# A change to a kernel

A Trainium2 kernel in raw Bass. Each change is traced through the code before it is run; then its result is given, and at the end why.

## The inputs

From the reference program:

~~~python
kernel_name = 'mk_perceiver_d1_seqx_r4_b6d09a'
~~~

The reference program's inputs, by name, type and shape:

~~~text
x: float32 [1, 128, 512]
ctx_2048: float32 [1, 12544, 512]
L0_xattn_Wq: float32 [512, 2048]
L0_xattn_Wk: float32 [512, 2048]
L0_xattn_Wv: float32 [512, 2048]
L0_xattn_Wo: float32 [2048, 512]
L0_attn_log_decay: float32 [16]
L0_attn_Wq: float32 [512, 512]
L0_attn_Wk: float32 [512, 512]
L0_attn_Wv: float32 [512, 512]
L0_attn_Wo: float32 [512, 512]
L0_attn_Wg1: float32 [512, 32]
L0_attn_Wg2: float32 [32, 512]
L0_attn_norm_w: float32 [512]
L0_ffn_w1: float32 [2048, 512]
L0_ffn_b1: float32 [2048]
L0_ffn_ln_g: float32 [2048]
L0_ffn_ln_b: float32 [2048]
L0_ffn_w2: float32 [512, 2048]
L0_ffn_b2: float32 [512]
~~~

## The kernel

This version passes the check below. Parts that the changes do not touch are left out, as marked.

~~~python
from contextlib import ExitStack
import concourse.bass as bass
from concourse import mybir
P = 128
D = 512
KC = D // P
H = 16
HD = 128
SKV = 12544
CT = 2
CW = CT * P
NCH = SKV // CW
CHW = KC * CW + CT * D
PW = CHW // H
QW = 4 * PW
F = 2048
AH = 16
AHD = D // AH
WP = 16
EPS = 1e-5
NP = H // 2
WIN = 3
RING = 4
BLK = 2 * P
SLOT = 2 * 7 * BLK
LAG = 2
# ... lines 27 to 32 stand in the diff
ALU = mybir.AluOpType
ACT = mybir.ActivationFunctionType
F32 = mybir.dt.float32
F16 = mybir.dt.float16
BF16 = mybir.dt.bfloat16
AX = mybir.AxisListType
def make_steps():
    steps = []
    for r in range(-1, NCH // WIN + 1):
        for e in range(NP):
            a = r * WIN + e * WIN // NP
            lo, hi = max(a, 0), min(a + WIN, NCH)
            if lo < hi:
                steps.append((e, lo, hi - lo))
    return steps
STEPS = make_steps()
NS = len(STEPS)
def user(c, last):
    of = [k for k, (_, a, w) in enumerate(STEPS) if a <= c < a + w]
    return of[-1] if last else of[0]
def make_splits():
    at = [-1 if c == 0 else user(c, False) - 2 if c < RING else user(c - RING, True) + 1 for c in range(NCH)]
    assert all(b - a >= 2 for a, b in zip(at, at[1:])) and all(user(c, False) - at[c] >= 2 for c in range(1, NCH))
    return at
# ... lines 57 to 70 left out
def perceiver_layer(nc, x_d, ctx_d, qk_d, vo_d, aw_d, wg1_d, wg2_d, w12_d, ld_d, normw_d, b1_d,
                    lng_d, lnb_d, b2_d, ident_d, diff_d, mask_d, out_d):
    es = ExitStack()
    with es:
        def sb(name, cols, dt=F32):
            return es.enter_context(nc.sbuf_tensor(name, [P, cols], dt))
        def pb(name, cols):
            return es.enter_context(nc.psum_tensor(name, [P, cols], F32))
# ... lines 79 to 84 stand in the diff
        nring = sb("nring", TRW)
        acc = sb("acc", H * D)
        stage = sb("stage", 8 * BLK)
        prob = sb("prob", 8 * WIN * P)
        pp = sb("pp", 2 * 7 * WIN * P, F16)
        pt = sb("pt", 2 * 2 * 7 * WIN * P, F16)
        part_e = sb("part_e", WIN * P)
        part_u = sb("part_u", WIN * P)
        part_v = sb("part_v", BLK)
        wst = sb("wst", 2 * D)
# ... lines 95 to 100 stand in the diff
        rsum = sb("rsum", H)
        alpha = sb("alpha", H)
        mx = sb("mx", 4)
        rl = sb("rl", 2)
        wabs = sb("wabs", 2 * WP)
        wsc = sb("wsc", 8)
        st = sb("st", 64)
        mhalf = sb("mhalf", AH)
# ... lines 109 to 115 stand in the diff
        ring_vo = bulk[:, VO:VO + NVO * SL]
        aw_q, lnbb = (pt[:, n * 2 * F:(n + 1) * 2 * F].bitcast(F32) for n in range(2))
        b2b, nwb = wst[:, 0:D], wst[:, D:2 * D]
        aw_k, aw_v, aw_o = (nring[:, n * KC * D:(n + 1) * KC * D] for n in range(3))
        xin, x1 = (nring[:, 3 * KC * D + n * D:3 * KC * D + (n + 1) * D] for n in range(2))
# ... lines 121 to 126 left out
        x2 = prob[:, 5 * D:6 * D]
        xt, qt = acc[:, 8 * D:9 * D], acc[:, 9 * D:9 * D + 2 * HD]
        def acc_of(h):
            at = (h + 4) % H * D
            return acc[:, at:at + D]
        def qk_place(i):
            return (i, 1) if i < 10 else ((0, 1, 2, 8, 9, 0)[i - 10], 2 + (i == 15))
        def qk_slot(i):
            n = qk_place(i)[0]
            if n >= 4:
                at = ring_slot((n - 2) // 2) * SLOT // 2
                return (bulk, nring)[n % 2][:, at:at + 2 * D]
            return (acc[:, 0:2 * D], wst[:, :], acc[:, 6 * D:8 * D], acc[:, 14 * D:16 * D])[n]
# ... lines 140 to 150 left out
        GROUP = 4
# ... lines 152 to 156 left out
        def t_moving(k, run, lo, blk, c):
            first, stride, n = run
            at = first * SLOT + ((lo * 7 + blk) * 2 + c) * P
# ... lines 160 to 162 left out
        def t_part(c, lo):
            at = ring_slot(c) * SLOT + lo * 7 * BLK
# ... lines 165 to 167 left out
        def q_part(e, lo, blk=0, n=1):
            at = 2 * TRW + ((e * 2 + lo) * 7 + blk) * BLK
            return bulk16[:, at:at + n * BLK]
        def n_part(c, lo, blk):
            at = ring_slot(c) * SLOT + (lo * 7 + blk) * BLK
            return nring16[:, at:at + BLK]
        ps_s = pb("ps_s", 1024)
        ps_t = pb("ps_t", 1024)
        ps_v = pb("ps_v", 1024)
        ps_w = pb("ps_w", 1024)
        ps_u, ps_a = ps_v[:, 0:D], ps_v[:, D:2 * D]
# ... lines 179 to 181 left out
        def h_turned(n):
            return (ps_t, ps_s)[n // 2][:, (n % 2) * D:(n % 2) * D + D // 2].bitcast(BF16)
        def h_bank(n):
            return (ps_s, ps_t)[n // 2][:, (n % 2) * D:(n % 2 + 1) * D]
# ... lines 186 to 189 left out
        def bank_a(k):
            return ps_s[:, D:D + cols(k)]
        def bank_e(k):
            return ps_s[:, D - cols(k):D]
        def bank_b(k):
            return ps_t[:, D - cols(k):D]
        def bank_d(k):
            return ps_t[:, D:D + cols(k)]
        def row_of(g):
            return (ps_w, ps_v)[g][:, D - BLK:D + BLK]
        def heads_of(k):
            return 2 * STEPS[k][0], 2 * STEPS[k][0] + 1
        def visit(k):
            return sum(e == STEPS[k][0] for e, _, _ in STEPS[:k])
# ... lines 204 to 214 stand in the diff
        in_vo = [sem(f"in_vo{k}") for k in range(NVO)]
        in_ctx = sem("in_ctx")
        in_nt = [sem(f"in_nt{g}") for g in range(2)]
# ... lines 218 to 223 stand in the diff
        in_bc = sem("in_bc")
        half_set = sem("half_set")
        dve = sem("dve")
        lnx = sem("lnx")
# ... lines 228 to 270 left out
        lo_done = sem("lo_done")
# ... lines 272 to 287 left out
        w_abs = sem("w_abs")
        w_sum = sem("w_sum")
        w_all = sem("w_all")
        w_step = sem("w_step")
        w_quant = sem("w_quant")
        dec_p = sem("dec_p")
# ... lines 294 to 300 stand in the diff
        o_cp = sem("o_cp")
        out_mm = sem("out_mm")
        x2_done = sem("x2_done")
        p_mm = sem("p_mm")
# ... lines 305 to 336 left out
        def p_at(k, g, lo=0, blk=0):
# ... lines 338 to 340 left out
        def pp_part(k, lo, blk, n=1):
            at = p_at(k, blk // GROUP, lo, blk % GROUP)
# ... lines 343 to 350 left out
        def nmax_of(k, g, before=0):
            at = (visit(k) - before) % 2 * H + heads_of(k)[g]
# ... lines 353 to 355 left out
        def q_piece(i):
            at = 0 if i % 2 else 2 * BLK
# ... lines 358 to 361 left out
        def _(sp):
            def load_qk(g):
                if g >= 10:
                    sp.wait_ge(qk_mm, (1, 2, 3, 9, 10, 11)[g - 10])
                sp.dma_start(qk_slot(g), qk_d[Q_ORDER[g]]).then_inc(in_qk[qk_place(g)[0]], 16)
            def load_ctx(c):
                if c:
                    sp.wait_ge(ctx_lo, 3 * c)
                for n, blk in enumerate((B11, B12, B21, B22)):
                    sp.dma_start(stage[:, blk * BLK:(blk + 1) * BLK].rearrange("p (c n) -> p c n", c=2),
                                 ctx_d[4 * c + n // 2].rearrange("p (c h n) -> p c h n", c=2, h=2)[:, :, n % 2]).then_inc(in_ctx, 16)
            def turn_n(c):
                sp.wait_ge(ctx_lo, 3 * (c + 1))
                if c >= RING:
                    sp.wait_ge(v4_done, user(c - RING, True) + 1)
                sp.dma_start_transpose(whole_slot(nring16, c).rearrange("p (t q) -> p t q", q=P),
                                       whole_slot(bulk16, c)).then_inc(in_nt[c % 2], 16)
            def turn_p(k, g):
                sp.wait_ge(lo_done, 5 * k + (2, 5)[g])
                if k >= LAG:
                    sp.wait_ge(v4_done, k - 1)
                at, n = p_at(k, g), (8, 6)[g] * cols(k)
                to = pt_at(k) + at
                sp.dma_start_transpose(pt[:, to:to + n].rearrange("p (t q) -> p t q", q=P), pp[:, at:at + n]).then_inc(in_pt[g], 16)
            sp.dma_start(xin0, x_d).then_inc(in_x, 16)
            sp.dma_start(ident[:, :], ident_d).then_inc(in_x, 16)
# ... lines 388 to 390 left out
            for g in range(2, 6):
                load_qk(g)
            load_ctx(1)
# ... lines 394 to 411 stand in the diff
            load_qk(12)
            for k in range(1, NS + 1):
                turn_p(k - 1, 0)
                turn_p(k - 1, 1)
                for c in range(1, NCH):
                    if SPLIT_AT[c] == k - 2:
# ... lines 418 to 433 stand in the diff
                    if SPLIT_AT[c] == k + 2:
                        load_ctx(c)
                if k == 3:
                    load_qk(13)
                    load_qk(14)
                elif k == 4:
                    load_qk(15)
            sp.wait_ge(s4_done, NS)
            sp.wait_ge(in_pt[1], 16 * NS)
            sp.dma_start(diff[:, :], diff_d).then_inc(in_const, 16)
            sp.dma_start(mask[:, :], mask_d).then_inc(in_const, 16)
            sp.dma_start(ld[:, :], ld_d.rearrange("(o n) -> o n", o=1).to_broadcast([P, AH])).then_inc(in_const, 16)
            sp.dma_start(wg1[:, :], wg1_d).then_inc(in_const, 16)
            sp.dma_start(wg2[0:AHD, :], wg2_d).then_inc(in_const, 16)
            for f in range(NVO, NVO + 3):
                load_vo(f)
            sp.wait_ge(v4_done, NS)
            sp.dma_start(aw_q, aw_d[0]).then_inc(in_aw, 16)
            for n, w in enumerate((aw_k, aw_v)):
                load_vo(NVO + 3 + n)
                sp.dma_start(w, aw_d[n + 1]).then_inc(in_aw2[n], 16)
            sp.dma_start(xin, x_d).then_inc(in_xr, 16)
            for f in range(NVO + 5, H):
                load_vo(f)
            sp.dma_start(aw_o, aw_d[3]).then_inc(in_aw2[2], 16)
            for n in range(2):
                sp.wait_ge(out_w[n], 16 * WP)
                sp.dma_start(tern[:, n * WP * D:(n + 1) * WP * D].rearrange("p (n d) -> p n d", d=D),
                             tern_d[n * WP:(n + 1) * WP].rearrange("n p d -> p n d")).then_inc(in_tern, 16)
            for dst, src, n in ((nwb, normw_d, D), (b1b, b1_d, F), (lngb, lng_d, F), (lnbb, lnb_d, F), (b2b, b2_d, D)):
                sp.dma_start(dst, src.rearrange("(o n) -> o n", o=1).to_broadcast([P, n])).then_inc(in_bc, 16)
            sp.wait_ge(res, 1)
            sp.dma_start(out_d, slot(15)).then_inc(stored, 16)
            sp.wait_ge(stored, 16)
        @block.gpsimd
        def _(pool):
# ... lines 470 to 475 left out
            def piece(t, n):
                return t[:, n * BLK:(n + 1) * BLK]
            sums_t = [4]
            def sum_t(j, at):
                pool.wait_ge(in_ctx, 64 * (j + 1))
                pool.wait_ge(s2_done, at + 1)
                for dst, a, b in T_SUMS:
                    nc.gpsimd.tensor_tensor(piece(stage, dst), piece(stage, a), piece(stage, b),
                                            ALU.subtract).then_inc(t_sum, 1)
# ... lines 485 to 487 left out
            def sums(k):
# ... lines 489 to 492 left out
                total = lsum[:, h:h + 2]
                for b, op in ((alpha, ALU.mult), (rsum, ALU.add)):
# ... lines 495 to 497 left out
            for k in range(NS):
                found = prep_at(k + 1)
                if k:
# ... lines 501 to 507 stand in the diff
            rsqrt_guess(2, st[:, 9:10], st[:, 8:9], 1)
            rsqrt_guess(3, st[:, 9:10], st[:, 8:9], 1)
            rsqrt_guess(4, st[:, 9:10], st[:, 8:9], 1)
            rsqrt_guess(5, st[:, 13:14], st[:, 12:13], 1)
        @block.scalar
        def _(act):
            act.wait_ge(ytp, 1)
            nc.scalar.activation(xt[:, :], ps_s[:, 0:D], ACT.Copy).then_inc(ytc, 1)
            def q_copy(ii):
# ... lines 517 to 519 left out
                nc.scalar.activation(qt[:, :], ps_c[:, BLK:2 * BLK], ACT.Copy).then_inc(q_cp, 1)
            def q_out(ii):
                q32_free(act, ii)
                for g, (bank, done) in enumerate(((ps_u, q_even), (ps_a, q_odd))):
                    act.wait_ge(qk_mm, 2 * ii + 1 + g)
                    nc.scalar.activation(q_piece(2 * ii + g), bank[:, :], ACT.Copy, scale=Q_SCALE).then_inc(done, 1)
            def q_hi_blocks(ii, at, n, done):
                act.wait_ge(q_even, ii + 1)
                act.wait_ge(q_odd, ii + 1)
                if at + n == 7:
# ... lines 530 to 532 left out
                nc.scalar.activation(q_part(STEPS[ii][0], 0, at, n), q_blocks(ii)[:, at * BLK:(at + n) * BLK], ACT.Copy).then_inc(done, 1)
            def q_hi_part(ii):
                q_hi_blocks(ii, 0, 7, q_hi)
            def split_hi(k):
# ... lines 537 to 540 left out
                if 0 < c < RING:
                    act.wait_ge(qk_mm, (6, 8, H)[c - 1])
                elif c:
                    turned(act, c - RING)
                nc.scalar.activation(t_part(c, 0), stage[:, 0:7 * BLK], ACT.Copy, scale=CTX_SCALE).then_inc(ctx_hi, 1)
            def exp_head(k, g):
                h = heads_of(k)[g]
                act.wait_ge(nm_done[g], k + 1)
                if k:
                    act.wait_ge(lo_done, 5 * k)
# ... lines 551 to 554 left out
                nc.scalar.activation(prob_of(k, g), scores_of(k, g), ACT.Exp, bias=nmax_of(k, g), scale=EXP_SCALE,
                                     accum_out=total).then_inc(exp_done[g], 1)
            def hi_part(k, blk, n, sums):
# ... lines 558 to 563 left out
                nc.scalar.activation(pp_part(k, 0, blk, n), prob_part(k, blk, n), ACT.Copy, scale=P_SCALE).then_inc(hi_done, 1)
            def value_a(k):
# ... lines 566 to 568 left out
                nc.scalar.activation(val_b, val_a, ACT.Copy).then_inc(va_copied, 1)
            def value_e_u(k):
                act.wait_ge(v5_done, k + 1)
                act.wait_ge(d_done, min(k + 1 + LAG, NS))
                nc.scalar.activation(part_e[:, 0:BLK], val_e, ACT.Copy).then_inc(ve_copied, 1)
# ... lines 574 to 576 left out
                nc.scalar.activation(part_v[:, :], val_b, ACT.Copy).then_inc(vu_copied, 1)
            def first_values(k):
                if k >= 4:
                    act.wait_ge(q_lo, 7 if k < 6 else NP)
                for g in (1, 0):
                    act.wait_ge((v4_done, ve_done)[g], k + 1)
                    nc.scalar.activation(acc_of(heads_of(k)[g]), row_of(g), ACT.Copy).then_inc(acc_done[g], 1)
            def score_a(k):
                act.wait_ge(s1_done, k + 1)
                nc.scalar.activation(bank_b(k), bank_a(k), ACT.Copy).then_inc(a_copied, 1)
            def score_e(k):
# ... lines 588 to 590 left out
                nc.scalar.activation(part_e[:, 0:cols(k)], bank_e(k), ACT.Copy).then_inc(e_copied, 1)
            def score_u(k):
                act.wait_ge(s6_done, k + 1)
                nc.scalar.activation(part_u[:, 0:cols(k)], bank_b(k), ACT.Copy).then_inc(u_copied, 1)
# ... lines 595 to 598 left out
            def step(k):
# ... lines 600 to 611 left out
                    q_hi_blocks(1, 3, 4, q_hi)
                elif k + 1 < NP:
                    q_hi_part(k + 1)
                if ii < NP:
# ... lines 616 to 626 stand in the diff
                if k >= LAG:
                    value_a(k - LAG)
                exp_head(k, 1)
                if k >= LAG:
# ... lines 631 to 650 left out
                if visit(k):
                    for g, h in enumerate(heads_of(k)):
                        last = nc.scalar.activation(alpha[:, h:h + 1], nmax_of(k, g, 1), ACT.Exp, bias=nmax_of(k, g), scale=-1.0)
                    last.then_inc(al_done, 1)
# ... lines 655 to 657 left out
            nc.scalar.activation(t_part(0, 0)[:, 0:3 * BLK], stage[:, 0:3 * BLK], ACT.Copy, scale=CTX_SCALE).then_inc(ctx_hi0, 1)
            q_copy(0)
            act.wait_ge(t_sum, 4)
            nc.scalar.activation(t_part(0, 0)[:, 3 * BLK:7 * BLK], stage[:, 3 * BLK:7 * BLK], ACT.Copy,
                                 scale=CTX_SCALE).then_inc(ctx_hi, 1)
            q_out(0)
            q_hi_blocks(0, 0, 3, q_hi0)
# ... lines 665 to 678 stand in the diff
                if f == 8:
                    act.wait_ge(dec_p, 4)
                    nc.scalar.activation(decay[:, :], decay[:, :], ACT.Exp).then_inc(dec_e, 1)
            act.wait_ge(ytp, 2)
            nc.scalar.activation(slot(1), ps_t[:, 0:D], ACT.Copy).then_inc(ytc, 1)
            for n, src in enumerate((ps_s[:, 0:D], ps_s[:, D:2 * D])):
                act.wait_ge(p_mm, n + 1)
                nc.scalar.activation(slot(3 + 2 * n), src, ACT.Silu).then_inc(a_silu, 1)
            act.wait_ge(p_mm, 3)
            nc.scalar.activation(g1t[0:AHD, :], ps_u[0:AHD, 0:P], ACT.Copy).then_inc(g1_cp, 1)
# ... lines 689 to 691 left out
            nc.scalar.activation(slot(12), ps_b[:, :], ACT.Tanh, scale=0.5).then_inc(a_exp, 1)
            nc.scalar.activation(rl[0:1, 0:1], ident[0:1, 0:1], ACT.Sqrt)
            act.wait_ge(ms_inv, 1)
            nc.scalar.activation(ms[:, 2 * AH:3 * AH], ms[:, 3 * AH:4 * AH], ACT.Sqrt).then_inc(ms_root, 1)
            nc.scalar.activation(rl[0:1, 1:2], mhalf[0:1, 0:1], ACT.Gelu)
            act.wait_ge(at_mm, 1)
            for n in range(2):
                nc.scalar.activation(slot(1)[:, n * BLK:(n + 1) * BLK], ps_t[:, n * BLK:(n + 1) * BLK], ACT.Copy).then_inc(at_cp, 1)
            act.wait_ge(x2_read, 1)
            nc.scalar.activation(x2[:, :], ps_c[:, :], ACT.Copy).then_inc(x2_done, 1)
            act.wait_ge(f_tp, 1)
            nc.scalar.activation(prob[:, :].bitcast(BF16)[:, 0:D], ps_a[:, 0:D // 2].bitcast(BF16), ACT.Copy).then_inc(f_tc, 1)
            def h_tanh(n):
                act.wait_ge(h_mm, n + 1)
                act.wait_ge(h_seed, 4)
                nc.scalar.activation(slot(8 + n), h_bank(n), ACT.Tanh, scale=st[:, 50:51]).then_inc(h_exp, 1)
            h_tanh(0)
            h_tanh(1)
            for n in range(4):
                act.wait_ge(h_silu, n + 1)
                nc.scalar.activation(slot(4 + n), slot(8 + n), ACT.Gelu, scale=st[:, 50:51]).then_inc(h_gelu, 1)
                if n < 2:
                    h_tanh(n + 2)
            for n in range(4):
                act.wait_ge(h_norm, n + 1)
                nc.scalar.activation(slot(8 + n), slot(n), ACT.Square, accum_out=st[:, 20 + n:21 + n]).then_inc(h_sq, 1)
            def h_round(n):
                act.wait_ge(f2_q, n + 1)
                nc.scalar.activation(h_bits(n), slot(n), ACT.Copy, bias=-MAGIC).then_inc(f2_b, 1)
            def h_copy(n):
                act.wait_ge(f2_tp, n + 1)
                nc.scalar.activation(h_rows_t(n), h_turned(n), ACT.Copy).then_inc(f2_tc[0], 1)
# ... lines 724 to 730 left out
        def _(v):
            chain = [0]
            def link(ins):
                chain[0] += 1
                ins.then_inc(dve, 1)
                v.wait_ge(dve, chain[0])
# ... lines 737 to 776 left out
            def q_lo_part(ii):
                v.wait_ge(q_hi, ii + 1)
                nc.vector.tensor_tensor(q_part(STEPS[ii][0], 1, 0, 7), q_blocks(ii), q_part(STEPS[ii][0], 0, 0, 7),
                                        ALU.subtract).then_inc(q_lo, 1)
            PIECES = ((0, 3), (3, 2), (5, 2))
            def split_lo(k, n):
# ... lines 783 to 785 left out
                at, m = PIECES[n][0] * BLK, PIECES[n][1] * BLK
# ... lines 787 to 790 left out
                nc.vector.scalar_tensor_tensor(t_part(c, 1)[:, at:at + m], stage[:, at:at + m], CTX_SCALE,
                                               t_part(c, 0)[:, at:at + m], ALU.mult, ALU.subtract).then_inc(ctx_lo, 1)
            maxima = [0]
            def add_and_max(k, g):
# ... lines 795 to 797 left out
                nc.vector.tensor_tensor_reduce(dst, a, b[:, 0:cols(k)], 1.0, (mx[:, 0:1], LOWEST)[g], ALU.add, ALU.max,
                                               accum_out=mx[:, 2 + g:3 + g]).then_inc(done, 1)
# ... lines 800 to 802 left out
            def nm_head(k, g):
# ... lines 804 to 811 left out
                else:
                    nc.vector.tensor_scalar(nmax_of(k, g), whole, -EXP_SCALE, None, ALU.mult).then_inc(nm_done[g], 1)
            def prob_sum(k, n):
                dst, a, b, op = ((S1, V21, V22, ALU.add), (S3, V21, V11, ALU.subtract),
                                 (S2, S1, V11, ALU.subtract), (S4, S2, V12, ALU.subtract))[n]
                if n == 0:
                    v.wait_ge(exp_done[0], k + 1)
                    if k:
                        v.wait_ge(lo_done, 5 * k)
# ... lines 821 to 825 left out
            def lo_part(k, blk, n, place):
                v.wait_ge(hi_done, 5 * k + place)
                nc.vector.scalar_tensor_tensor(pp_part(k, 1, blk, n), prob_part(k, blk, n), P_SCALE, pp_part(k, 0, blk, n),
                                               ALU.mult, ALU.subtract).then_inc(lo_done, 1)
            def add_values(k, g):
# ... lines 831 to 834 left out
                nc.vector.scalar_tensor_tensor(acc_of(h), acc_of(h), alpha[:, h:h + 1], row_of(g), ALU.mult,
                                               ALU.add).then_inc(acc_done[g], 1)
            def value_sum_d(k):
# ... lines 838 to 840 left out
                    v.wait_ge(acc_done[0], k)
                nc.vector.tensor_tensor(val_d, val_b, part_e[:, 0:BLK], ALU.subtract).then_inc(vd_done, 1)
            def value_sum_e(k):
# ... lines 844 to 856 stand in the diff
                    nc.vector.tensor_scalar(piece, piece, -MAGIC, 1.0, ALU.add, ALU.min).then_inc(w_step, 1)
                else:
# ... lines 859 to 864 stand in the diff
                    split_lo(k, 0)
                if k == 0:
                    q_lo_plain(1)
# ... lines 868 to 878 left out
                elif k == 1:
# ... lines 880 to 889 left out
                    q_four_sums(k + 2)
                if k > LAG and put_off(k - LAG):
                    value_sum_d(k - LAG)
# ... lines 893 to 899 stand in the diff
                if k == QUANT_AT - 1:
                    v.wait_ge(w_all, 1)
                    link(nc.vector.tensor_scalar(wsc[:, 6:8], wsc[:, 2:4], 1.0 / (F * D), 1e-5, ALU.mult, ALU.max))
                    link(nc.vector.reciprocal(wsc[:, 4:6], wsc[:, 6:8]))
                prob_sum(k, 0)
                split_lo(k, 1)
                quant(k, 0)
                for n in range(1, 4):
# ... lines 908 to 913 stand in the diff
                    value_sum_e(k - LAG)
                lo_part(k, V22, 3, 1)
                lo_part(k, S1, 1, 2)
# ... lines 917 to 927 left out
            for n, (dst, a, b) in enumerate(T_SUMS):
                nc.vector.tensor_tensor(*(stage[:, m * BLK:(m + 1) * BLK] for m in (dst, a, b)), ALU.subtract).then_inc(t_sum, 1)
# ... lines 930 to 936 left out
            for k in range(NS - 1):
                step(k)
            def norm_head(f):
                h = Q_ORDER[f]
                final = last_step(h // 2)
# ... lines 942 to 961 stand in the diff
            diff3 = diff[:, :].rearrange("p (o t) -> p o t", o=1).to_broadcast([P, 4, P])
            mask3 = mask[:, :].rearrange("p (o t) -> p o t", o=1).to_broadcast([P, 4, P])
# ... lines 964 to 969 stand in the diff
                    value_sum_d(k)
                    value_sum_e(k)
                    add_values(k, 1)
                    add_values(k, 0)
                if 4 <= f < 8:
                    v.wait_ge(in_const, 16 * 5)
                    nc.vector.tensor_tensor(dec3[:, f - 4], diff3, ld3[:, f - 4].to_broadcast([P, 4, P]), ALU.mult).then_inc(dec_p, 1)
                elif 10 <= f < 14:
                    v.wait_ge(dec_e, 1)
# ... lines 979 to 985 stand in the diff
                v.wait_ge(sc_mm, j + 1)
                src = (ps_s[:, 0:D], ps_s[:, D:2 * D], ps_t[:, 0:D], ps_t[:, D:2 * D])[j]
                nc.vector.tensor_tensor(slot(8 + j), src, decay[:, j * D:(j + 1) * D], ALU.mult).then_inc(sc_dec, 1)
            for n, src in enumerate((ps_u, ps_a)):
                v.wait_ge(ao_mm, n + 1)
                nc.vector.tensor_copy(slot(15)[:, n * BLK:(n + 1) * BLK], src[:, 0:BLK]).then_inc(ao_cp, 1)
            v.wait_ge(a_exp, 1)
            v.wait_ge(ao_tp, 1)
            link(nc.vector.scalar_tensor_tensor(slot(13), slot(12), 1.0, ps_t[:, 0:D], ALU.add, ALU.mult))
            link(nc.vector.tensor_tensor(slot(14), slot(13), slot(13), ALU.mult))
            link(nc.vector.tensor_reduce(ms[:, 0:AH], slot(14).rearrange("p (h e) -> p h e", h=AH), AX.X, ALU.add))
            link(nc.vector.tensor_scalar(ms[:, AH:2 * AH], ms[:, 0:AH], 0.25 / AHD, EPS, ALU.mult, ALU.add))
            nc.vector.reciprocal(ms[:, 3 * AH:4 * AH], ms[:, AH:2 * AH]).then_inc(ms_inv, 1)
            v.wait_ge(in_bc, 16 * 5)
            nc.vector.scalar_tensor_tensor(slot(13), slot(13), 0.5, nwb, ALU.mult, ALU.mult)
            refine(ms[:, 2 * AH:3 * AH], ms[:, AH:2 * AH], ms[:, 0:AH])
            nc.vector.tensor_tensor(slot(14).rearrange("p (h e) -> p h e", h=AH),
                                    slot(13).rearrange("p (h e) -> p h e", h=AH),
                                    ms[:, 2 * AH:3 * AH].rearrange("p (h o) -> p h o", o=1).to_broadcast([P, AH, AHD]),
                                    ALU.mult).then_inc(an_done, 1)
            def row_factors(f):
                link(nc.vector.tensor_scalar(st[:, 17:18], st[:, 17:18], f, 1e-5, ALU.mult, ALU.max))
                link(nc.vector.reciprocal(st[:, 18:19], st[:, 17:18]))
                link(nc.vector.tensor_scalar(st[:, 18:19], st[:, 18:19], 127.0, f, ALU.mult, ALU.mult))
            def to_8_bits(y):
                link(nc.vector.tensor_scalar(y, y, st[:, 18:19], MAGIC, ALU.mult, ALU.add))
                return nc.vector.tensor_scalar(y, y, MAGIC + 127.0, MAGIC - 128.0, ALU.min, ALU.max)
            def back_factor(w):
                link(nc.vector.tensor_scalar(st[:, 19:20], st[:, 17:18], 1.0 / 127.0, wsc[:, 6 + w:7 + w], ALU.mult,
# ... lines 1015 to 1019 left out
            nc.vector.tensor_scalar(st[:, 8:9], st[:, 7:8], 1.0 + EPS, EPS * EPS, ALU.mult, ALU.add).then_inc(lnx, 1)
            nc.vector.tensor_scalar(y, ps_c[:, :], st[:, 6:7], None, ALU.subtract).then_inc(x2_read, 1)
# ... lines 1022 to 1026 left out
            nc.vector.tensor_scalar(slot(2)[:, 0:D // 2].bitcast(BF16), y, -MAGIC, None, ALU.add).then_inc(f_q, 1)
# ... lines 1028 to 1031 left out
            for n in range(4):
                nc.vector.tensor_scalar(h_bank(n), b1b[:, n * D:(n + 1) * D], st[:, 51:52], None, ALU.mult).then_inc(h_seed, 1)
            v.wait_ge(x2_done, 1)
            nc.vector.tensor_tensor(slot(14), x2[:, :], b2b, ALU.add).then_inc(x2_b2, 1)
            def h_silu_of(n):
                v.wait_ge(h_exp, n + 1)
                nc.vector.scalar_tensor_tensor(slot(8 + n), slot(8 + n), 1.0, h_bank(n), ALU.add,
                                               ALU.mult).then_inc(h_silu, 1)
# ... lines 1040 to 1052 left out
            for n in range(4):
                last = nc.vector.scalar_tensor_tensor(slot(n), slot(4 + n), st[:, 6:7], lngb[:, n * D:(n + 1) * D],
# ... lines 1055 to 1082 left out
        def _(pe):
            mm = nc.tensor.matmul
            def transposes(dst, src, n, idn):
                for k in range(n):
                    last = nc.tensor.transpose(dst[:, k * P:(k + 1) * P], src[:, k * P:(k + 1) * P], idn[:, :])
                return last
            pe.wait_ge(dve, 1)
            def seed(n, bank):
                for _ in range(n):
                    for c in range(KC):
                        mm(bank[:, c * P:(c + 1) * P], identb[:, :], identb[:, :], start=(c == 0), stop=(c == KC - 1),
                           skip_group_check=True)
# ... lines 1095 to 1100 left out
            def q_heads(ii):
                if ii >= 5:
                    pe.wait_ge(acc_done[0], ii - 4)
                for i in (2 * ii, 2 * ii + 1):
                    w = qk_slot(i)
                    pe.wait_ge(in_qk[qk_place(i)[0]], 16 * qk_place(i)[1])
                    for c in range(KC):
                        last = mm(ps_c[:, BLK + (i % 2) * HD:BLK + (i % 2 + 1) * HD], w[:, c * HD:(c + 1) * HD], xt[:, c * P:(c + 1) * P],
                                  start=(c == 0), stop=(c == KC - 1), skip_group_check=True)
                last.then_inc(q_mm, 1)
            def q_prime(i):
# ... lines 1112 to 1117 left out
                for c in range(KC):
                    last = mm((ps_u, ps_a)[i % 2][:, c * P:(c + 1) * P], w[:, D + c * P:D + (c + 1) * P],
                              qt[:, (i % 2) * HD:(i % 2 + 1) * HD], start=True, stop=True)
                last.then_inc(qk_mm, 1)
            def product(k, dst, a, b, first, last):
                e = STEPS[k][0]
                for c in range(2):
                    for qlo, tlo in ((0, 0), (0, 1), (1, 0)):
                        at = 0
# ... lines 1127 to 1172 left out
            def step(k):
                _, a, w = STEPS[k]
                if k == 0:
                    pe.wait_ge(q_lo0, 1)
                elif k == 1:
                    pe.wait_ge(q_lo0, 2)
                elif k < NP:
                    pe.wait_ge(q_lo, k + 1)
                if k:
                    pe.wait_ge(exp_done[0], k)
                pe.wait_ge(ctx_lo, 3 * (a + w))
                ii = k + 2
                product(k, bank_a(k), A11, B11, True, False).then_inc(s1_done, 1)
                if k > LAG and put_off(k - LAG - 1):
                    last_value(k - LAG - 1)
                if k < 2:
                    pe.wait_ge(q_lo, k + 1)
                product(k, bank_e(k), S1, T1, True, False).then_inc(s5_done, 1)
                pe.wait_ge(a_copied, k + 1)
                product(k, bank_b(k), S2, T2, False, False).then_inc(s6_done, 1)
                product(k, bank_a(k), A12, B21, False, True).then_inc(s2_done, 1)
                if ii < NP:
                    q_heads(ii)
                pe.wait_ge(u_copied, k + 1)
                product(k, bank_b(k), S3, T3, False, False).then_inc(s7_done, 1)
                pe.wait_ge(e_copied, k + 1)
                product(k, bank_e(k), S4, B22, False, True).then_inc(s3_done, 1)
                if ii < NP:
                    q_prime(2 * ii)
                pe.wait_ge(d_done, k + 1)
                product(k, bank_b(k), A22, T4, False, True).then_inc(s4_done, 1)
                if ii < NP:
                    q_prime(2 * ii + 1)
                if k >= LAG:
                    values(k - LAG)
            for ii in range(2):
                q_heads(ii)
                seed(1, ps_b)
                q_prime(2 * ii)
                q_prime(2 * ii + 1)
# ... lines 1213 to 1225 stand in the diff
                if f >= 2:
# ... lines 1227 to 1240 stand in the diff
            for f in range(1, H):
                if f + 1 < H:
                    turn(f + 1)
                finish(f)
                if f in (1, 2):
                    values(NS - 3 + f)
                if f == 3:
                    pe.wait_ge(acc_done[1], NS)
                    pe.wait_ge(acc_done[0], NS)
# ... lines 1250 to 1254 left out
            add_out(H - 2)
            add_out(H - 1)
            def keep_warm(n, *banks):
                for i in range(n):
                    mm(banks[i % len(banks)], identb[:, :], wter[:, 0:D], start=True, stop=True)
            keep_warm(14, ps_s[:, 0:D])
            pe.wait_ge(ydone, 2)
            transposes(ps_t, acc, KC, ident).then_inc(ytp, 1)
            pe.wait_ge(ytc, 2)
            yt = slot(1)
            for n, (w, s) in enumerate(((aw_q, in_aw), (aw_k, in_aw2[0]))):
                pe.wait_ge(s, 16)
                for e in range(KC):
                    for c in range(KC):
                        last = mm(ps_s[:, n * D + e * P:n * D + (e + 1) * P], w[:, c * D + e * P:c * D + (e + 1) * P],
                                  yt[:, c * P:(c + 1) * P], start=(c == 0), stop=(c == KC - 1))
                last.then_inc(p_mm, 1)
            for c in range(KC):
                last = mm(ps_u[0:AHD, 0:P], wg1[:, c * AHD:(c + 1) * AHD], yt[:, c * P:(c + 1) * P], start=(c == 0),
                          stop=(c == KC - 1))
            last.then_inc(p_mm, 1)
            pe.wait_ge(a_silu, 2)
            for e in range(4):
                for j in range(4):
                    last = mm(h_bank(j)[:, e * P:(e + 1) * P],
                              slot(5)[AHD * j:AHD * (j + 1), e * P:(e + 1) * P],
                              slot(3)[AHD * j:AHD * (j + 1), e * P:(e + 1) * P], start=True, stop=True)
                    if e == 3:
                        last.then_inc(sc_mm, 1)
            pe.wait_ge(in_aw2[1], 16)
            for c in range(KC):
                last = mm(ps_a[:, :], yt[:, c * P:(c + 1) * P], aw_v[:, c * D:(c + 1) * D], start=(c == 0),
                          stop=(c == KC - 1))
            last.then_inc(p_mm, 1)
            pe.wait_ge(g1_cp, 1)
            mm(ps_b[:, :], g1t[0:AHD, :], wg2[0:AHD, :], start=True, stop=True).then_inc(p_mm, 1)
            pe.wait_ge(a_silu, 3)
            pe.wait_ge(sc_dec, 4)
            for e in range(4):
                for j in range(4):
                    h = 4 * e + j
                    last = mm((ps_u, ps_a)[e // 2][AHD * j:AHD * (j + 1), e % 2 * P:(e % 2 + 1) * P],
                              slot(7)[:, h * AHD:(h + 1) * AHD], slot(8 + j)[:, e * P:(e + 1) * P], start=True, stop=True)
                if e % 2:
                    last.then_inc(ao_mm, 1)
            for n in range(2):
                pe.wait_ge(ao_cp, n + 1)
                last = transposes(ps_t[:, n * BLK:(n + 1) * BLK], slot(15)[:, n * BLK:(n + 1) * BLK], 2, ident)
            last.then_inc(ao_tp, 1)
# ... lines 1304 to 1311 left out
            for c in range(KC):
                pe.wait_ge(at_cp, c // 2 + 1)
                last = mm(ps_c[:, :], slot(1)[:, c * P:(c + 1) * P], aw_o[:, c * D:(c + 1) * D], start=False,
                          stop=(c == KC - 1))
            last.then_inc(ap_mm, 1)
            def second(n):
                pe.wait_ge(f2_tc[n // 3], n + 1 if n < 3 else 1)
                for k in range(4):
                    c = 4 * n + k
                    last = mm(ps_c[:, :], h_rows_t(n)[:, k * P:(k + 1) * P], tern[:, WP * D + c * D:WP * D + (c + 1) * D],
# ... lines 1322 to 1330 left out
            for n in range(4):
                pe.wait_ge(h_seed, n + 1)
                for c in range(KC):
                    last = mm(h_bank(n), rows_t[:, c * P:(c + 1) * P], tern[:, c * F + n * D:c * F + (n + 1) * D],
# ... lines 1335 to 1351 left out
            last = second(3)
# ... lines 1353 to 1402 left out
~~~

## The check

Each version is built for the chip and then run in the instruction-level simulator with its race detector on. The run must end, and the outputs must be finite and agree with the reference within bounds. A version can fail by a data race, a semaphore race, a deadlock, NaN or inf, wrong values, a read of memory that it has not written, or a refusal by the build. The simulator fills memory that was never written with NaN and refuses most reads of bytes that still belong to an earlier tile.

## Change 1, to the kernel above

~~~diff
--- before.py
+++ after.py
@@ -27,6 +27,9 @@
 CTX_SCALE = 4.0
 Q_SCALE = 16.0
 P_SCALE = 2.0 ** 14
+U_SCALE = 16.0
+W_SCALE = 64.0
+O_SCALE = 64.0
 EXP_SCALE = float(HD) ** -0.5 / (CTX_SCALE * Q_SCALE)
 MAGIC = 1.5 * 2.0 ** 23
 LOWEST = -3.0e38
@@ -79,6 +82,7 @@
         def sem(name):
             return es.enter_context(nc.semaphore(name))
         tern_d = nc.dram_tensor("tern_d", [2 * WP, P, D], BF16, kind="Internal").ap()
+        vo16_d = nc.dram_tensor("vo16_d", [2 * H, P, 2 * D], F16, kind="Internal").ap()
         TRW = 7 * BLK * RING
         QSW = 7 * BLK
         bulk = sb("bulk", TRW + NP * QSW)
@@ -95,6 +99,7 @@
         wter = sb("wter", 2 * D, BF16)
         ident = sb("ident", P)
         identb = sb("identb", P, BF16)
+        identh = sb("identh", P, F16)
         ld = sb("ld", AH)
         nmax = sb("nmax", 2 * H)
         lsum = sb("lsum", H)
@@ -109,7 +114,8 @@
         bulk16 = bulk[:, :].bitcast(F16)
         nring16 = nring[:, :].bitcast(F16)
         SL = 2 * D
-        un, ut, ot = prob[:, 2 * D:4 * D], prob[:, 4 * D:6 * D], part_u[:, 0:3 * P]
+        un, ut, ot = (t.bitcast(F16) for t in (prob[:, 2 * D:4 * D], prob[:, 4 * D:6 * D], part_u[:, 0:3 * P]))
+        halves = wter[:, :].bitcast(F16)
         VO, NVO = TRW + 3 * QSW, 8
         tern = bulk[:, 0:WP * D].bitcast(BF16)
         b1b, lngb = (bulk[:, WP * D + n * F:WP * D + (n + 1) * F] for n in range(2))
@@ -204,11 +210,17 @@
         def alphas(k):
             return sum(visit(i) > 0 for i in range(k + 1))
         def vo_slot(f):
-            return ring_vo[:, (f % NVO) * SL:(f % NVO + 1) * SL]
+            return ring_vo[:, (f % NVO) * SL:(f % NVO + 1) * SL].bitcast(F16)
+        def un_part(f, lo, n=1):
+            at = (f % 2) * 2 * D + lo * D
+            return un[:, at:at + n * D]
+        def ot_part(f, lo):
+            at = (f % 3) * 2 * P + lo * P
+            return ot[:, at:at + P]
         def last_step(e):
             return max(k for k, step in enumerate(STEPS) if step[0] == e)
         Q_ORDER = [h for k in range(NP) for h in heads_of(k)]
-        ABS_AT, QUANT_AT = 10, 50
+        ABS_AT, VO_AT, QUANT_AT = 10, 28, 62
         in_x = sem("in_x")
         in_const = sem("in_const")
         in_qk = [sem(f"in_qk{k}") for k in range(10)]
@@ -218,6 +230,9 @@
         in_pt = [sem(f"in_pt{g}") for g in range(2)]
         in_w = [sem(f"in_w{k}") for k in range(2)]
         out_w = [sem(f"out_w{k}") for k in range(2)]
+        vo_hi = sem("vo_hi")
+        vo_lo = sem("vo_lo")
+        out_v = sem("out_v")
         in_tern = sem("in_tern")
         in_aw = sem("in_aw")
         in_aw2 = [sem(f"in_aw2{n}") for n in range(3)]
@@ -294,7 +309,10 @@
         dec_e = sem("dec_e")
         dec_m = sem("dec_m")
         rl_done = sem("rl_done")
-        un_done = sem("un_done")
+        rl_scaled = sem("rl_scaled")
+        un_hi = sem("un_hi")
+        un_lo = sem("un_lo")
+        o_hi = sem("o_hi")
         ut_mm = sem("ut_mm")
         ut_cp = sem("ut_cp")
         o_mm = sem("o_mm")
@@ -394,18 +412,33 @@
             for g in range(6, 10):
                 load_qk(g)
             def load_w(n):
-                if n >= 2 * WP + 2:
-                    sp.wait_ge(w_quant, n - 2 * WP - 1)
-                elif n >= 2:
+                if n >= 2:
                     sp.wait_ge(w_abs, n - 1)
-                sp.dma_start(wst[:, (n % 2) * D:(n % 2 + 1) * D], w12_d[n % (2 * WP)]).then_inc(in_w[n % 2], 16)
+                sp.dma_start(wst[:, (n % 2) * D:(n % 2 + 1) * D], w12_d[n]).then_inc(in_w[n % 2], 16)
+            def load_halves(m):
+                if m >= 2:
+                    sp.wait_ge(vo_lo, m - 1)
+                else:
+                    sp.wait_ge(w_abs, 2 * WP - 1 + m)
+                sp.dma_start(wst[:, (m % 2) * D:(m % 2 + 1) * D],
+                             vo_d[Q_ORDER[m // 2]][:, (m % 2) * D:(m % 2 + 1) * D]).then_inc(in_w[m % 2], 16)
+            def store_halves(m):
+                sp.wait_ge(vo_lo, m + 1)
+                sp.dma_start(vo16_d[m], halves).then_inc(out_v, 16)
+            def load_quant(n):
+                if n >= 2:
+                    sp.wait_ge(w_quant, n - 1)
+                else:
+                    sp.wait_ge(vo_lo, 2 * H - 1 + n)
+                sp.dma_start(wst[:, (n % 2) * D:(n % 2 + 1) * D], w12_d[n]).then_inc(in_w[n % 2], 16)
             def store_w(n):
                 sp.wait_ge(w_quant, n + 1)
                 sp.dma_start(tern_d[n], wter[:, (n % 2) * D:(n % 2 + 1) * D]).then_inc(out_w[n % 2], 16)
             def load_vo(f):
                 if f >= NVO:
                     sp.wait_ge(out_mm, f - NVO + 1)
-                sp.dma_start(vo_slot(f), vo_d[Q_ORDER[f]]).then_inc(in_vo[f % NVO], 16)
+                sp.dma_start(vo_slot(f).rearrange("p (n d) -> p n d", n=2),
+                             vo16_d[2 * f:2 * f + 2].rearrange("n p d -> p n d")).then_inc(in_vo[f % NVO], 16)
             turn_n(0)
             load_qk(10)
             load_qk(11)
@@ -418,16 +451,22 @@
                         turn_n(c)
                 if k == last_step(5) + 1:
                     sp.wait_ge(s4_done, last_step(5) + 1)
+                    sp.wait_ge(out_v, 16 * 2 * H)
                     for f in range(5):
                         load_vo(f)
                 if k == last_step(7) + 1:
                     sp.wait_ge(s4_done, last_step(7) + 1)
                     for f in range(5, NVO):
                         load_vo(f)
-                if 0 <= k - ABS_AT + 1 < 2 * WP:
-                    load_w(k - ABS_AT + 1)
+                if 0 <= k - ABS_AT + 1 < WP:
+                    load_w(2 * (k - ABS_AT + 1))
+                    load_w(2 * (k - ABS_AT + 1) + 1)
+                if 0 <= k - VO_AT - 1 < 2 * H:
+                    store_halves(k - VO_AT - 1)
+                if 0 <= k - VO_AT + 1 < 2 * H:
+                    load_halves(k - VO_AT + 1)
                 if 0 <= k - QUANT_AT + 1 < 4 * WP and (k - QUANT_AT) % 2:
-                    load_w(2 * WP + (k - QUANT_AT + 1) // 2)
+                    load_quant((k - QUANT_AT + 1) // 2)
                 if 0 <= k - QUANT_AT - 1 < 4 * WP and (k - QUANT_AT) % 2:
                     store_w((k - QUANT_AT - 1) // 2)
                 for c in range(2, NCH):
@@ -501,7 +540,7 @@
                     sums(k - 1)
                 if found is not None:
                     sum_t(found, k)
-                if k == ABS_AT + 2 * WP + 1:
+                if k == ABS_AT + WP + 1:
                     pool.wait_ge(w_sum, 1)
                     nc.gpsimd.partition_all_reduce(wsc[:, 2:4], wsc[:, 0:2], P, bass.bass_isa.ReduceOp.add).then_inc(w_all, 1)
             sums(NS - 1)
@@ -616,11 +655,18 @@
                     q_copy(ii)
                 if k <= NP:
                     split_hi(k)
-                if 0 <= k - ABS_AT < 2 * WP:
-                    n = k - ABS_AT
-                    piece = wst[:, (n % 2) * D:(n % 2 + 1) * D]
-                    act.wait_ge(in_w[n % 2], 16 * (n // 2 + 1))
-                    nc.scalar.activation(piece, piece, ACT.Abs, accum_out=wabs[:, n:n + 1]).then_inc(w_abs, 1)
+                if 0 <= k - ABS_AT < WP:
+                    for n in (2 * (k - ABS_AT), 2 * (k - ABS_AT) + 1):
+                        piece = wst[:, (n % 2) * D:(n % 2 + 1) * D]
+                        act.wait_ge(in_w[n % 2], 16 * (n // 2 + 1))
+                        nc.scalar.activation(piece, piece, ACT.Abs, accum_out=wabs[:, n:n + 1]).then_inc(w_abs, 1)
+                if 0 <= k - VO_AT < 2 * H:
+                    m = k - VO_AT
+                    act.wait_ge(in_w[m % 2], 16 * (WP + m // 2 + 1))
+                    if m:
+                        act.wait_ge(out_v, 16 * m)
+                    nc.scalar.activation(halves[:, 0:D], wst[:, (m % 2) * D:(m % 2 + 1) * D], ACT.Copy,
+                                         scale=W_SCALE).then_inc(vo_hi, 1)
                 exp_head(k, 0)
                 if ii < NP:
                     q_out(ii)
@@ -665,14 +711,26 @@
             q_copy(1)
             q_hi_blocks(0, 3, 4, q_hi)
             q_out(1)
-            for k in range(NS):
+            for k in range(NS - 1):
                 step(k)
+            def norm_hi(f):
+                act.wait_ge(rl_scaled, f + 1)
+                if f >= 2:
+                    act.wait_ge(ut_mm, f - 1)
+                else:
+                    act.wait_ge(lo_done, 5 * (NS - 1))
+                nc.scalar.activation(un_part(f, 0), acc_of(Q_ORDER[f]), ACT.Copy, scale=rl[:, f % 2:f % 2 + 1]).then_inc(un_hi, 1)
+            norm_hi(0)
+            norm_hi(1)
+            step(NS - 1)
             for f in range(H):
                 act.wait_ge(ut_mm, f + 1)
                 if f >= 2:
                     act.wait_ge(o_mm, f - 1)
-                nc.scalar.activation(ut[:, (f % 2) * D:(f % 2 + 1) * D], ps_s[:, (f % 2) * D:(f % 2 + 1) * D],
-                                     ACT.Copy).then_inc(ut_cp, 1)
+                nc.scalar.activation(ut[:, (f % 2) * 2 * D:(f % 2 + 1) * 2 * D],
+                                     ps_s[:, (f % 2) * D:(f % 2 + 1) * D].bitcast(F16), ACT.Copy).then_inc(ut_cp, 1)
+                if f + 2 < H:
+                    norm_hi(f + 2)
                 if f in (2, 3):
                     value_a(NS - 4 + f)
                     value_e_u(NS - 4 + f)
@@ -844,13 +902,20 @@
                 v.wait_ge(v3_done, k + 1)
                 v.wait_ge(vu_copied, k + 1)
                 nc.vector.tensor_tensor(val_e, part_v[:, :], val_e, ALU.subtract).then_inc(ve_done, 1)
+            def halves_lo(k):
+                m = k - VO_AT
+                if not 0 <= m < 2 * H:
+                    return
+                v.wait_ge(vo_hi, m + 1)
+                nc.vector.scalar_tensor_tensor(halves[:, D:2 * D], wst[:, (m % 2) * D:(m % 2 + 1) * D], W_SCALE,
+                                               halves[:, 0:D], ALU.mult, ALU.subtract).then_inc(vo_lo, 1)
             def quant(k, m):
                 if not 0 <= k - QUANT_AT < 4 * WP or (k - QUANT_AT) % 2:
                     return
                 n = (k - QUANT_AT) // 2
                 piece = wst[:, (n % 2) * D:(n % 2 + 1) * D]
                 if m == 0:
-                    v.wait_ge(in_w[n % 2], 16 * (WP + n // 2 + 1))
+                    v.wait_ge(in_w[n % 2], 16 * (2 * WP + n // 2 + 1))
                     nc.vector.tensor_scalar(piece, piece, wsc[:, 4 + n // WP:5 + n // WP], MAGIC, ALU.mult, ALU.add).then_inc(w_step, 1)
                 elif m == 1:
                     v.wait_ge(w_step, 2 * n + 1)
@@ -859,6 +924,8 @@
                     v.wait_ge(w_step, 2 * n + 2)
                     if n >= 2:
                         v.wait_ge(out_w[n % 2], 16 * (n // 2))
+                    else:
+                        v.wait_ge(out_v, 16 * 2 * H)
                     nc.vector.tensor_scalar(wter[:, (n % 2) * D:(n % 2 + 1) * D], piece, -1.0, None, ALU.max).then_inc(w_quant, 1)
             def step(k):
                 if k > NP:
@@ -893,7 +960,7 @@
                     value_sum_e(k - LAG)
                 if k <= NP:
                     split_lo(k, 0)
-                if k == ABS_AT + 2 * WP + 1:
+                if k == ABS_AT + WP + 1:
                     v.wait_ge(w_abs, 2 * WP)
                     nc.vector.tensor_reduce(wsc[:, 0:2], wabs[:, :].rearrange("p (m n) -> p m n", m=2), AX.X,
                                             ALU.add).then_inc(w_sum, 1)
@@ -908,6 +975,7 @@
                     prob_sum(k, n)
                 split_lo(k, 2)
                 quant(k, 1)
+                halves_lo(k)
                 if k >= LAG and not put_off(k - LAG):
                     value_sum_d(k - LAG)
                 if k >= LAG and not visit(k - LAG) and not put_off(k - LAG):
@@ -942,20 +1010,31 @@
                 v.wait_ge(l_done, 2 * alphas(final))
                 for g in range(2):
                     v.wait_ge(acc_done[g], final + 1)
-                nc.vector.reciprocal(rl[:, f % 2:f % 2 + 1], lsum[:, h:h + 1]).then_inc(rl_done, 1)
+                factor = rl[:, f % 2:f % 2 + 1]
+                if f >= 2:
+                    v.wait_ge(un_hi, f - 1)
+                nc.vector.reciprocal(factor, lsum[:, h:h + 1]).then_inc(rl_done, 1)
                 v.wait_ge(rl_done, f + 1)
-                if f >= 2:
-                    v.wait_ge(ut_mm, f - 1)
-                nc.vector.tensor_scalar(un[:, (f % 2) * D:(f % 2 + 1) * D], acc_of(h), rl[:, f % 2:f % 2 + 1],
-                                        1.0 / (P_SCALE * CTX_SCALE), ALU.mult, ALU.mult).then_inc(un_done, 1)
+                nc.vector.tensor_scalar(factor, factor, U_SCALE / (P_SCALE * CTX_SCALE), None, ALU.mult).then_inc(rl_scaled, 1)
+            def norm_lo(f):
+                v.wait_ge(un_hi, f + 1)
+                nc.vector.scalar_tensor_tensor(un_part(f, 1), acc_of(Q_ORDER[f]), rl[:, f % 2:f % 2 + 1], un_part(f, 0),
+                                               ALU.mult, ALU.subtract).then_inc(un_lo, 1)
             def o_copy(f):
+                src = ps_t[:, (f % 2) * D:(f % 2) * D + P]
+                factor = O_SCALE / (U_SCALE * W_SCALE)
                 v.wait_ge(o_mm, f + 1)
                 if f >= 3:
                     v.wait_ge(out_mm, f - 2)
-                nc.vector.tensor_copy(ot[:, (f % 3) * P:(f % 3 + 1) * P], ps_t[:, (f % 2) * D:(f % 2) * D + P]).then_inc(o_cp, 1)
+                nc.vector.tensor_scalar(ot_part(f, 0), src, factor, None, ALU.mult).then_inc(o_hi, 1)
+                v.wait_ge(o_hi, f + 1)
+                nc.vector.scalar_tensor_tensor(ot_part(f, 1), src, factor, ot_part(f, 0), ALU.mult, ALU.subtract).then_inc(o_cp, 1)
             v.wait_ge(lo_done, 5 * (NS - 1))
+            link(nc.vector.tensor_copy(identh[:, :], ident[:, :]))
             norm_head(0)
             norm_head(1)
+            norm_lo(0)
+            norm_lo(1)
             step(NS - 1)
             dec3 = decay[:, :].rearrange("p (j e t) -> p j e t", j=4, e=4)
             ld3 = ld[:, :].rearrange("p (e j o) -> p j e o", e=4, o=1)
@@ -964,6 +1043,7 @@
             for f in range(H):
                 if f + 2 < H:
                     norm_head(f + 2)
+                    norm_lo(f + 2)
                 o_copy(f)
                 if f in (1, 2):
                     k = NS - 3 + f
@@ -979,7 +1059,7 @@
                     nc.vector.tensor_tensor(dec3[:, f - 10], dec3[:, f - 10], mask3, ALU.mult).then_inc(dec_m, 1)
             v.wait_ge(out_mm, H)
             v.wait_ge(in_xr, 16)
-            link(nc.vector.tensor_tensor(x1[:, :], ps_u[:, :], xin[:, :], ALU.add))
+            link(nc.vector.scalar_tensor_tensor(x1[:, :], ps_u[:, :], 1.0 / (O_SCALE * W_SCALE), xin[:, :], ALU.mult, ALU.add))
             layer_norm(x1[:, :], slot(0))
             v.wait_ge(dec_m, 4)
             for j in range(4):
@@ -1213,13 +1293,14 @@
             for k in range(NS):
                 step(k)
             def turn(f):
-                pe.wait_ge(un_done, f + 1)
+                pe.wait_ge(un_lo, f + 1)
                 pe.wait_ge(exp_done[0], NS)
                 if f >= 2:
                     pe.wait_ge(ut_cp, f - 1)
-                transposes(ps_s[:, (f % 2) * D:(f % 2 + 1) * D], un[:, (f % 2) * D:(f % 2 + 1) * D], KC, ident).then_inc(ut_mm, 1)
+                transposes(ps_s[:, (f % 2) * D:(f % 2 + 1) * D].bitcast(F16), un_part(f, 0, 2), 2 * KC, identh).then_inc(ut_mm, 1)
             def finish(f):
                 w = vo_slot(f)
+                u = ut[:, (f % 2) * 2 * D:(f % 2 + 1) * 2 * D]
                 pe.wait_ge(in_vo[f % NVO], 16 * (f // NVO + 1))
                 pe.wait_ge(exp_done[1], NS)
                 pe.wait_ge(ut_cp, f + 1)
@@ -1227,14 +1308,18 @@
                     pe.wait_ge(o_cp, f - 1)
                 for c in range(KC):
                     half = (c + 2) % KC
-                    last = mm(ps_t[:, (f % 2) * D:(f % 2) * D + HD], w[:, half * HD:(half + 1) * HD],
-                              ut[:, (f % 2) * D + c * P:(f % 2) * D + (c + 1) * P], start=(c == 0), stop=(c == KC - 1))
+                    for wlo, ulo in ((0, 0), (0, 1), (1, 0)):
+                        last = mm(ps_t[:, (f % 2) * D:(f % 2) * D + HD], w[:, wlo * D + half * HD:wlo * D + (half + 1) * HD],
+                                  u[:, ulo * D + c * P:ulo * D + (c + 1) * P], start=(c == 0 and wlo == 0 and ulo == 0),
+                                  stop=(c == KC - 1 and wlo == 1))
                 last.then_inc(o_mm, 1)
             def add_out(f):
                 w = vo_slot(f)
                 pe.wait_ge(o_cp, f + 1)
-                mm(ps_u[:, :], ot[:, (f % 3) * P:(f % 3 + 1) * P], w[:, D:2 * D], start=(f == 0), stop=(f == H - 1),
-                   skip_group_check=True).then_inc(out_mm, 1)
+                for olo, wlo in ((0, 0), (0, 1), (1, 0)):
+                    last = mm(ps_u[:, :], ot_part(f, olo), w[:, (2 + wlo) * D:(3 + wlo) * D], start=(f == 0 and olo == 0 and wlo == 0),
+                              stop=(f == H - 1 and olo == 1), skip_group_check=True)
+                last.then_inc(out_mm, 1)
             turn(0)
             turn(1)
             finish(0)
~~~

### Trace

1. Hunks in order.
- Scales U/W/O are added.
- `vo16_d` (DRAM F16) and `identh` (256 B per partition) are new.
- `un`, `ut`, `ot` become F16 views; `halves` views `wter` as F16.
- `vo_slot`, `un_part`, `ot_part` are F16; VO_AT=28 and QUANT_AT=62 are set.
- New semaphores: `vo_hi`, `vo_lo`, `out_v`, `rl_scaled`, `un_hi`, `un_lo`, `o_hi`.
- SP: `load_w` does two pieces per step; `load_halves`, `store_halves`, `load_quant` are added; `load_vo` reads `vo16_d`.
- Pool, and the vector `w_sum`, move to step ABS_AT+WP+1.
- Scalar: two Abs per step, the high halves, `norm_hi`, the last step peeled, and an F16 `ut` copy.
- Vector: `halves_lo`, a changed `quant` wait, `norm_head` split with `norm_lo`, a two-part `o_copy`, and a scaled x1.
- PE: F16 transposes and three-term products.

2. Step counts. r=-1 gives 5 steps (e=3..7), r=0..15 give 128, and r=16 gives 3 (chunk 48, e=0,1,2). NS=136. The first eight e values are 3,4,5,6,7,0,1,2, and the last steps of e=3..7 are 128..132, then 133, 134, 135 for e=0,1,2.

3. Views. `un` spans 2D fp32 = 4D F16, and `un_part` reaches (1*2+1)*D+D = 4D. `ut` is the same. `ot` is 3P fp32 = 6P F16 and `ot_part` ends at 2*2P+2P = 6P. `vo_slot` is 1024 fp32 = 2048 F16. Rows 2f and 2f+1 of `vo16_d` give hi0, lo0, hi1, lo1. `finish` reads `wlo * D` and `add_out` reads `(2 + wlo) * D`, so the indices match.

4. Abs. SP at k=9 loads 0 and 1. At k=10 it loads 2 and 3, waiting `w_abs` 1 and 2, both given by the scalar engine at step 10 before `exp_head(10, 0)`. The last pair, 30 and 31, loads at k=24 and waits for 30, which step 24 reaches. `w_sum` at step 27 waits for 32, reached at step 25. This closes.

5. Halves. Does `wst` or `wter` get overwritten early? `load_halves(0)` waits `w_abs` 31, `load_halves(1)` waits 32, and m>=2 waits `vo_lo` m-1, which means piece m-2 was read by both engines. The scalar wait is 16*(16+m//2+1), matching 16 earlier loads per parity. The single `halves` buffer is guarded by `act.wait_ge(out_v, 16 * m)`, and `store_halves(m)` waits `vo_lo` m+1. One store is in flight at a time.

6. Does that tighter handshake stall? At step 29 the scalar engine waits for `out_v` 16, issued in SP iteration 29 after `turn_p(28, 1)`, which needs `lo_done` 145. Those five low parts need `hi_done` from scalar step 28, issued earlier, and `halves_lo(28)` stands before them in the vector step. No printed wait requires scalar step 29. Closed on the printed lines.

7. Quantising. SP at k=61 issues `load_quant(0)` after `vo_lo` 31, and n=1 at k=63 waits 32. The vector wait is 16*(32+n//2+1): 16 Abs and 16 halves loads per parity are counted. The first writes to `wter` wait `out_v` 512, which all 32 stores give. The loads of `vo16_d` wait 512 too.

8. Normalising before the last step. Vector `norm_head(0)` needs `acc_done` 129 (final=128), already past, and gives `rl_scaled` 1; `norm_head(1)` gives 2. Scalar `norm_hi(0)` and `norm_hi(1)` wait for 1 and 2 and for `lo_done` 675, which comes from step 134. Vector `norm_lo(0)` and `norm_lo(1)` follow. The last step has width 1, so eight blocks of 128 would end at 2D, below `un`; the layout lines of `prob` are left out. Values for steps 132 and 133 are copied in scalar steps 134 and 135, if `value_e_u` has the same k-LAG place that `value_a(k - LAG)` shows.

9. The tail loops, f=0.
- Vector: `norm_head(2)` gives `rl_scaled` 3; `norm_lo(2)` waits `un_hi` 3.
- Scalar: after `ut_mm` 1 it copies `ut`, then `norm_hi(2)` gives `un_hi` 3.
- PE: `turn(0)`, `turn(1)`, `finish(0)` give `o_mm` 1, and `o_copy(0)` runs.
All advance.

10. The tail, f=1.
- Vector: `norm_head(3)` gives `rl_scaled` 4. Scalar f=1 copies and `norm_hi(3)` gives `un_hi` 4, so `norm_lo(3)` passes.
- PE: `turn(2)` needs `un_lo` 3 and `finish(1)` needs `ut_cp` 2; both hold, so `o_copy(1)` passes.
- Vector then meets `if f in (1, 2)` with `k = NS - 3 + f` = 134, and runs `value_sum_d(134)` and `value_sum_e(134)`. The latter has `v.wait_ge(vu_copied, k + 1)`, that is 135.

11. Who gives `vu_copied` 135? It is incremented in `value_e_u`, once per step number. The copy for 134 is printed in the scalar tail: `if f in (2, 3): value_a(NS - 4 + f)` and `value_e_u(NS - 4 + f)`, so f=2 serves 134. In scalar iteration f=2 the order is now: wait `ut_mm` 3 (given by `turn(2)`), wait `o_mm` 1, copy `ut`, then `norm_hi(4)`, and only afterwards `value_a(134)`.

12. Can `norm_hi(4)` run? It begins with `act.wait_ge(rl_scaled, f + 1)`, that is 5. `rl_scaled` is incremented only in `norm_head`. Calls so far: 0 and 1 before the loop, 2 at f=0, 3 at f=1, giving a value of 4. `norm_head(4)` is in vector iteration f=2, behind `value_sum_e(134)` on the same in-order stream. So the scalar engine waits for the vector engine's f=2 iteration, while the vector engine at f=1 waits for the copy that the scalar engine issues after `norm_hi(4)`.

13. Could another party break the loop? PE in iteration f=1 enters `values(134)`. It cannot raise `rl_scaled` or `vu_copied`. SP and Pool raise neither. The wait is by exact counts, so no timing escapes it. Before the change the scalar tail had only `ut_mm` and `o_mm` waits before `value_a`, so no such edge existed.

14. Remaining places. `rl` reuse: `norm_head(f)` waits `un_hi` f-1, and the in-place scaling waits `rl_done`. `un_part` reuse: `norm_hi` waits `ut_mm` f-1, and `norm_lo` follows `un_hi`. Transposes write 1024 F16 = 2 KiB, one bank, in even aligned runs, the case the Trainium skill's PSUM page describes as each element landing at its own address; input and output are both F16. Scales: U/(P*CTX), then O/(U*W), then 1/(O*W) on the sum with W again leave 1/(P*CTX), as before. `ot` reuse waits `out_mm` f-2.

15. Weighing. The data paths, counts and scales close. The cycle of steps 10 to 12 holds on every schedule: vector at `vu_copied` 135, scalar at `rl_scaled` 5. No earlier certain fault was found, so the forecast is a deadlock in the tail.

Verdict before the run: it deadlocks (chance of passing: 3 in 100).

### Result

The version deadlocked.

~~~text
DeadlockException: Deadlock detected!
simulate(): machine quiescent with 39 timeline(s) still parked — deadlock:
  core 0 I-10377: parked on SemWait { wait: SyncWait { sync_type: semaphore, id: 213, ant_name: Some("rl_scaled"), wait_mode: sem_ge_imm, wait_value: Some(5), wait_reg: None }, receive_overhead_ns: 4 }
  core 0 I-1612: parked on SemWait { wait: SyncWait { sync_type: semaphore, id: 221, ant_name: Some("out_mm"), wait_mode: sem_ge_imm, wait_value: Some(1), wait_reg: None }, receive_overhead_ns: 0 }
  core 0 I-17754: parked on SemWait { wait: SyncWait { sync_type: semaphore, id: 191, ant_name: Some("v7_done"), wait_mode: sem_ge_imm, wait_value: Some(135), wait_reg: None }, receive_overhead_ns: 11 }
  core 0 I-2774: parked on SemWait { wait: SyncWait { sync_type: semaphore, id: 140, ant_name: Some("lnx"), wait_mode: sem_ge_imm, wait_value: Some(2), wait_reg: None }, receive_overhead_ns: 35 }
  core 0 I-37115: parked on SemWait { wait: SyncWait { sync_type: semaphore, id: 194, ant_name: Some("va_copied"), wait_mode: sem_ge_imm, wait_value: Some(135), wait_reg: None }, receive_overhead_ns: 29 }
[cut]
~~~

## Trying a fix

Steps 10 to 12 found it: the scalar wait `rl_scaled` 5 is `norm_hi(4)`. It stands before `value_a(134)`, so `va_copied` 135 is missing, and with it `v7_done` 135 and the vector engine's route to `norm_head(4)`. The message is cut.

~~~diff
--- before.py
+++ after.py
@@ -730,9 +730,9 @@
                 nc.scalar.activation(ut[:, (f % 2) * 2 * D:(f % 2 + 1) * 2 * D],
                                      ps_s[:, (f % 2) * D:(f % 2 + 1) * D].bitcast(F16), ACT.Copy).then_inc(ut_cp, 1)
-                if f + 2 < H:
-                    norm_hi(f + 2)
                 if f in (2, 3):
                     value_a(NS - 4 + f)
                     value_e_u(NS - 4 + f)
+                if f + 2 < H:
+                    norm_hi(f + 2)
                 if f == 8:
                     act.wait_ge(dec_p, 4)
~~~

The copies for 134 and 135 now precede `norm_hi(4)` and `norm_hi(5)`, so the vector engine leaves f=1 and f=2 and gives `rl_scaled` 5 and 6. In the printed lines those copies need nothing from the moved calls. No count or buffer changes. The remaining risk is a race or wrong value in the F16 tail, which the deadlock kept from running to its end. Chance of passing: 85 in 100.

The patched version passed the check.

The run confirms in the simulator that the move ends the deadlock; the patched version was not run on a chip. It cures the fault, at f=3 too, and keeps the whole change. `norm_hi(4)` and `norm_hi(5)` give up their place before the delayed copies. The cause's link from `va_copied` to `v7_done` rests on left-out lines of `values` and `value_sum_d`, as does part of what `value_a` and `value_e_u` wait for.

## Why change 1 failed

Each stream blocks at its own `wait_ge`, so a count raised behind that wait cannot arrive until the wait is met. The rule comes from the code. The Trainium skill's page on hangs lists unsatisfiable semaphore waits as a cause, so a chip would hang too (not run).

Before the change the vector engine did the normalising itself, inside `norm_head`. The scalar stream then needed only head 2's normalising, through `ut_mm` 3, ahead of the delayed copies for 134, and not head 4's.

The trace in hindsight. The forecast was right, and step 12 decided it. Step 15 is very likely false in "vector at `vu_copied` 135": no such wait is among the five that the message shows before its cut, and the vector engine likely stops earlier, inside `value_sum_d(134)`. Steps 10 and 11 chose `vu_copied` because the waits of `value_sum_d` are left out; the missing copy comes from the same held-back pair, so the cycle stands. Steps 6 and 8 lean on left-out lines of the steps and of the layout. The patched version settles those doubts for the simulator: the `halves` handshake, the early `norm_hi` and the scales hold.

To carry over. When a producer's work moves to another engine's stream inside a loop that looks ahead, compare the count its new wait needs with the count the other stream can reach before it needs anything issued behind that wait, especially in iterations that also finish delayed work.
